# A change to a kernel

A Trainium2 kernel in Tile for eight cores. Each change is traced through the code before it is run; then its result is given, and at the end why.

## The inputs

From the reference program:

~~~python
kernel_name = 'mk_xattn_ffn_d1_seqx_r2_95a615'
~~~

The reference program's inputs, by name, type and shape, before any split over the cores:

~~~text
x: bfloat16 [1, 4096, 512]
ctx_1024: bfloat16 [1, 3202, 512]
L0_xattn_Wq: bfloat16 [512, 512]
L0_xattn_bq: bfloat16 [512]
L0_xattn_Wk: bfloat16 [512, 512]
L0_xattn_bk: bfloat16 [512]
L0_xattn_Wv: bfloat16 [512, 512]
L0_xattn_bv: bfloat16 [512]
L0_xattn_Wo: bfloat16 [512, 512]
L0_xattn_bo: bfloat16 [512]
L0_ffn_W_enc: bfloat16 [512, 1024]
L0_ffn_b_enc: bfloat16 [1024]
L0_ffn_W_s2c: bfloat16 [1024, 64]
L0_ffn_b_s2c: bfloat16 [64]
L0_ffn_Wr: bfloat16 [64, 8]
L0_ffn_br: bfloat16 [8]
L0_ffn_W1: bfloat16 [8, 64, 512]
L0_ffn_b1: bfloat16 [8, 512]
L0_ffn_W2: bfloat16 [8, 512, 64]
L0_ffn_b2: bfloat16 [8, 64]
L0_ffn_W_c2s: bfloat16 [64, 1024]
L0_ffn_b_c2s: bfloat16 [1024]
L0_ffn_W_dec: bfloat16 [1024, 512]
L0_ffn_b_dec: bfloat16 [512]
L0_ffn_ln_g: bfloat16 [512]
L0_ffn_ln_b: bfloat16 [512]
~~~

## The kernel

This version passes the check below.

~~~python
from concourse import mybir, bass
from concourse.masks import make_identity
BF = mybir.dt.bfloat16
F32 = mybir.dt.float32
ALU = mybir.AluOpType
ACTF = mybir.ActivationFunctionType
AX = mybir.AxisListType
SCALE = 32.0 ** -0.5
EPS = 1e-5
SH0, SH1, SH2 = 25.0, 38.0, 52.0
def input_shard_spec():
    return {}
def kernel(tc, ins, outs):
    nc = tc.nc
    out = outs[0]
    x, ctx = ins["x"], ins["ctx_1024"]
    W = {k.split("_", 2)[2]: ins[k] for k in ins if k.startswith("L0_")}
    with (
        tc.sbuf_pool(name="cst", bufs=1) as cst,
        tc.sbuf_pool(name="wk", bufs=2) as wk,
        tc.sbuf_pool(name="wf", bufs=2) as wf,
        tc.sbuf_pool(name="big", bufs=3) as big,
        tc.sbuf_pool(name="pp", bufs=4) as pp,
        tc.psum_pool(name="pS", bufs=3) as pS,
        tc.psum_pool(name="pX", bufs=1) as pX,
        tc.psum_pool(name="pO", bufs=1) as pO,
    ):
        build(tc, nc, out, x, ctx, W, cst, wk, wf, big, pp, pS, pX, pO)
def build(tc, nc, out, x, ctx, W, cst, wk, wf, big, pp, pS, pX, pO):
    V, A, G, T = nc.vector, nc.scalar, nc.gpsimd, nc.tensor
    MT = mybir.EngineType
    def mk(name, shape, dt=BF):
        return cst.tile(shape, dt, name=name)
    ident = mk("ident", [128, 128])
    wn = {}
    WT = {n: mk(f"{n}T", [128, 4, 512]) for n in ("Wk", "Wq", "Wv", "Wo")}
    def load_w(n, eng):
        wn[n] = big.tile([128, 4, 512], BF, name=f"{n}n", tag="big")
        eng.dma_start(out=wn[n][:], in_=W[n].rearrange("(m p) i -> p m i", p=128))
    man = tc.manual_schedule(engines={MT.PE, MT.Activation, MT.DVE, MT.Pool, MT.SP})
    man.__enter__()
    load_w("Wk", nc.scalar)
    pid = nc.sync.partition_id()
    xt = [mk(f"xt{t}", [128, 512]) for t in range(4)]
    ct = [mk(f"ct{t}", [128, 512]) for t in range(4)]
    def load_x(t):
        for b2 in range(2):
            nc.sync.dma_start(out=xt[t][64 * b2:64 * b2 + 64, :], in_=x[0, bass.ds(1024 * t + 512 * b2 + 64 * pid, 64), :])
    def load_c(t):
        if t < 3:
            nc.sync.dma_start(out=ct[t][:], in_=ctx[0, bass.ds(1024 * t + 128 * pid, 128), :])
        else:
            nc.sync.dma_start(out=ct[3][0:16, :], in_=ctx[0, bass.ds(3072 + 16 * pid, 16), :])
            nc.sync.dma_start(out=ct[3][16:18, :], in_=ctx[0, 3200:3202, :])
    def row1(ap):
        return ap.rearrange("(o n) -> o n", o=1)
    def bcast(t_, ap, n):
        nc.sync.dma_start(out=t_[:], in_=row1(ap[:]).broadcast_to([128, n]))
    load_x(0)
    load_c(0)
    e0 = mk("e0", [128, 512])
    V.memset(e0[:], 0.0)
    wrm = pX.tile([128, 512], F32, name="wrm", tag="XY")
    def warm(n):
        for _ in range(n):
            T.matmul(wrm[:], lhsT=e0[:, 128:256], rhs=e0[:], start=True, stop=True)
    one1 = mk("one1", [128, 1])
    V.memset(one1[:], 1.0)
    one1e = mk("one1e", [128, 1])
    A.activation(one1e[:], one1[:], ACTF.Exp, bias=-1.0)
    load_w("Wq", nc.scalar)
    ident_build(nc, ident)
    brow = {}
    for n in ("bk", "bq"):
        brow[n] = wf.tile([1, 512], BF, name=n + "r", tag="xn2" if n == "bk" else "xT2")
        nc.sync.dma_start(out=brow[n][:], in_=row1(W[n][:]))
    load_w("Wv", nc.sync)
    bvb = mk("bvb", [128, 512])
    bcast(bvb, W["bv"], 512)
    load_c(1)
    load_x(1)
    ones = mk("ones", [128, 32])
    V.memset(ones[:], 1.0)
    ones25 = mk("ones25", [128, 32])
    V.memset(ones25[:], 0.0)
    V.memset(ones25[0:2, :], 1.0)
    nhalf = mk("nhalf", [128, 1], F32)
    V.memset(nhalf[:], -0.5)
    stat = mk("stat", [128, 4], F32)
    msk = mk("msk", [128, 2, 64])
    G.memset(msk[:], 1.0)
    G.affine_select(msk[:].rearrange("p a (R i) -> p a R i", R=2), msk[:].rearrange("p a (R i) -> p a R i", R=2),
                    pattern=[[32, 2], [64, 2], [1, 32]], compare_op=ALU.is_ge, fill=0.0, base=0, channel_multiplier=-1)
    wenc = mk("wenc", [128, 4, 1024])
    ws2c = mk("ws2c", [128, 8, 64])
    w1a = mk("w1a", [65, 8, 512])
    w2 = mk("w2", [128, 32, 64])
    wc2s = mk("wc2s", [65, 1024])
    wdec = mk("wdec", [128, 8, 512])
    wra = mk("wra", [65, 8])
    bs2c = mk("bs2c", [64, 1])
    bs2cf = mk("bs2cf", [64, 1], F32)
    bob, gb, lbb = mk("bob", [128, 512]), mk("gb", [128, 512]), mk("lbb", [128, 512])
    rows = {n: mk(n, [128, ln]) for n, ln in (("benc", 1024), ("b2r", 512), ("bdec", 512))}
    gate_t = mk("gate_t", [128, 8])
    def late_loads():
        for t_ in rows.values():
            G.memset(t_[:], 0.0)
        sy = nc.sync
        load_w("Wo", sy)
        sy.dma_start(out=wenc[:], in_=W["W_enc"].rearrange("(k p) n -> p k n", p=128))
        load_c(2)
        load_x(2)
        sy.dma_start(out=rows["benc"][0:1, :], in_=row1(W["b_enc"][:]))
        sy.dma_start(out=ws2c[:], in_=W["W_s2c"].rearrange("(k p) n -> p k n", p=128))
        sy.dma_start(out=bs2c[:], in_=W["b_s2c"][:].rearrange("(n o) -> n o", o=1), allow_slow_non_contiguous=True)
        bcast(bob, W["bo"], 512)
        sy.dma_start(out=wra[0:64], in_=W["Wr"][:, :])
        sy.dma_start(out=wra[64:65], in_=row1(W["br"][:]))
        sy.dma_start(out=w1a[0:64], in_=W["W1"].rearrange("e m n -> m e n"))
        sy.dma_start(out=w1a[64:65], in_=W["b1"].rearrange("(o e) n -> o e n", o=1))
        sy.dma_start(out=w2[:], in_=W["W2"].rearrange("e (k p) n -> p (e k) n", p=128))
        sy.dma_start(out=rows["b2r"][0:1, :], in_=row1(W["b2"].rearrange("e m -> (e m)")))
        sy.dma_start(out=wc2s[0:64], in_=W["W_c2s"][:, :])
        sy.dma_start(out=wc2s[64:65], in_=row1(W["b_c2s"][:]))
        sy.dma_start(out=wdec[:], in_=W["W_dec"].rearrange("(k p) n -> p k n", p=128))
        sy.dma_start(out=rows["bdec"][0:1, :], in_=row1(W["b_dec"][:]))
        bcast(gb, W["ln_g"], 512)
        bcast(lbb, W["ln_b"], 512)
        load_x(3)
        load_c(3)
    evc = [0]
    def wtrans(n, eng=None):
        if n == "Wo":
            wop = big.tile([128, 4, 512], BF, name="wop", tag="big")
            for m in range(4):
                for h in range(2):
                    G.tensor_copy(wop[:, m, :].rearrange("p (a R c h) -> p h R a c", a=4, R=8, h=2)[:, h],
                                  wn[n][:, m, :].rearrange("p (R h a c) -> p h R a c", R=8, a=4, h=2)[:, h])
            yield 0.0, 0.0, 5.0
        for k in range(4):
            if n == "Wo":
                ps = pO.tile([128, 512], BF, name="ps_wt", tag="o")
            else:
                ps = pS.tile([128, 512], BF, name="ps_wt", tag="S")
            for m in range(4):
                src = wop if n == "Wo" else wn[n]
                T.transpose(ps[:, 128 * m:128 * m + 128], src[:, m, 128 * k:128 * k + 128], ident[:])
            o, i = WT[n][:, k, :], ps[:]
            if n in ("Wq", "Wk"):
                o = o.rearrange("p (m S c) -> p S m c", m=4, S=8)
                i = i.rearrange("p (S m c) -> p S m c", m=4, S=8)
            if n != "Wo" and k % 2:
                A.activation(o, i, ACTF.Copy)
            else:
                V.tensor_copy(o, i)
            yield 0.3, 0.6, 0.0
    bT = {n: mk(n + "T", [128, 4], F32) for n in ("bk", "bq")}
    def bias_t(n):
        bp = wf.tile([1, 512], BF, name=n + "p", tag="yg" if n == "bk" else "on")
        V.tensor_copy(bp[:].rearrange("p (m S c) -> p S m c", m=4, S=8), brow[n][:].rearrange("p (S m c) -> p S m c", m=4, S=8))
        ps = pO.tile([128, 4], F32, name="ps_b", tag="o")
        for m in range(4):
            T.matmul(ps[:, m:m + 1], lhsT=bp[:, 128 * m:128 * m + 128], rhs=one1[0:1, 0:1], start=(m == 0), stop=(m == 3), skip_group_check=True)
        V.tensor_copy(bT[n][:], ps[:])
    QT = [mk(f"QT{t}", [128, 2, 8, 32]) for t in range(4)]
    KT = [mk(f"KT{t}", [128, 8, 128 if t < 3 else 18]) for t in range(4)]
    VT = [mk(f"VT{t}", [128, 8, 64]) for t in range(3)] + [mk("VT3", [128, 64])]
    V25r = mk("V25r", [2, 8, 64])
    KT25 = mk("KT25", [128, 128])
    KT24 = mk("KT24", [128, 8, 16])
    V25 = mk("V25", [128, 64])
    V.memset(KT25[:], 0.0)
    V.memset(V25[:], 0.0)
    OR = [mk(f"OR{t}", [128, 4, 128]) for t in range(4)]
    LR = [mk(f"LR{t}", [128, 4, 128], F32) for t in range(4)]
    GT = [nc.dram_tensor(f"GT{t}", [8, 128, 512], BF) for t in range(3)] + [mk("GT3", [128, 8, 512])]
    shared = [t_[:] for t_ in (*QT, *KT, *VT, V25r, *OR, *LR, GT[3])] + [GT[t][:, :, :] for t in range(3)]
    def ln_stats(src, nm):
        st = wk.tile([128, 6], F32, name="st", tag="st")
        V.bn_stats(st[:], src)
        mv = wk.tile([128, 2], F32, name="mv", tag="mv" + nm)
        V.bn_aggr(mv[:], st[:])
        ve = wk.tile([128, 1], F32, name="ve", tag="ve")
        V.tensor_scalar(ve[:], mv[:, 1:2], EPS, None, ALU.add)
        rs = wk.tile([128, 1], F32, name="rs", tag="rs" + nm)
        G.tensor_tensor(rs[:], ve[:], nhalf[:], ALU.pow)
        return mv, rs
    win = [False]
    def transp(src, n, dst, pool, tag):
        if win[0]:
            pool, tag = pS, "S"
        ps = pool.tile([128, 4, 128], BF, name="ps_t", tag=tag)
        for k in range(4):
            T.transpose(ps[:, k, 0:n], src[0:n, 128 * k:128 * k + 128], ident[0:n, 0:n])
        V.tensor_copy(dst[:, :, 0:n], ps[:, :, 0:n])
    with tc.collective(replica_groups=[list(range(8))], shared_outs=shared, sems=16) as cc:
        sem_i = [0]
        def exchange(items):
            sem = cc.sems[sem_i[0]]
            sem_i[0] += 1
            tot = 0
            for o, i, pat, kind in items:
                sz = {"sizes": {"a": 4, "c": 8}} if "(a c) (S f)" in pat else {}
                tot += cc.remote_dma_broadcast_einops(o, i, remote_sem=sem, **{kind: pat}, **sz)
            cc.wait_inc(sem, tot, acquire=[it[0] for it in items])
        PQ = "R (S c) a f -> S (a c) R f"
        class Qkv:
            def __init__(self, t):
                self.t, self.nk = t, (128 if t < 3 else 18)
                self.early = t == 0
            def ps(self, shape, dt, nm):
                if self.early:
                    return pS.tile(shape, dt, name=nm, tag="S")
                return pO.tile(shape, dt, name=nm, tag="o")
            def c_t(self):
                self.cT = wk.tile([128, 4, 128], BF, name="cT", tag="cT")
                transp(ct[self.t], self.nk, self.cT, pO, "o")
            def k_mm(self):
                nk = self.nk
                self.ks = wk.tile([128, 4, 128], BF, name="ks", tag="ks")
                ps = self.ps([128, 4, 128], F32, "ps_k")
                for m in range(4):
                    for k in range(4):
                        T.matmul(ps[:, m, 0:nk], lhsT=WT["Wk"][:, k, 128 * m:128 * m + 128], rhs=self.cT[:, k, 0:nk],
                                 start=(m == 0 and k == 0), stop=(m == 3 and k == 3), skip_group_check=True)
                V.tensor_tensor(self.ks[:, :, 0:nk], ps[:, :, 0:nk], bT["bk"][:].unsqueeze(2).broadcast_to([128, 4, nk]), ALU.add)
            def ln(self):
                t = self.t
                mv, rs = ln_stats(xt[t][:], "q")
                self.xn = wk.tile([128, 512], BF, name="xn", tag="xn")
                V.tensor_scalar(self.xn[:], xt[t][:], mv[:, 0:1], rs[:], ALU.subtract, ALU.mult)
            def x_t(self):
                self.xT = wk.tile([128, 4, 128], BF, name="xT", tag="xT")
                transp(self.xn, 128, self.xT, pO, "o")
            def q_mm(self):
                self.qs = wk.tile([128, 4, 128], BF, name="qs", tag="qs")
                ps = self.ps([128, 4, 128], F32, "ps_q")
                for m in range(4):
                    for k in range(4):
                        T.matmul(ps[:, m, :], lhsT=WT["Wq"][:, k, 128 * m:128 * m + 128], rhs=self.xT[:, k, :],
                                 start=(m == 0 and k == 0), stop=(m == 3 and k == 3), skip_group_check=True)
                V.tensor_tensor(self.qs[:], ps[:], bT["bq"][:].unsqueeze(2).broadcast_to([128, 4, 128]), ALU.add)
            def v_mm(self):
                nk = self.nk
                self.vs = wk.tile([128, 512], BF, name="vs", tag="vs")
                ps = self.ps([128, 512], F32, "ps_v")
                for k in range(4):
                    T.matmul(ps[0:nk, :], lhsT=self.cT[:, k, 0:nk], rhs=WT["Wv"][:, k, :], start=(k == 0), stop=(k == 3))
                V.tensor_tensor(self.vs[0:nk, :], ps[0:nk, :], bvb[0:nk, :], ALU.add)
            def q_items(self):
                t = self.t
                return [(QT[t][64 * par:64 * par + 64, b], self.qs[:, :, 64 * b + 32 * par:64 * b + 32 * par + 32], PQ, "rearrange")
                        for b in range(2) for par in range(2)]
            def k_items(self):
                t = self.t
                return [(KT[t][64 * par:64 * par + 64], self.ks[:, :, 0:self.nk], PQ, "rearrange") for par in range(2)]
            def v_items(self):
                t = self.t
                if t < 3:
                    return [(VT[t][:], self.vs[:], "R p (S f) -> S p R f", "rearrange")]
                return [(VT[3][:], self.vs[0:16, :], "R p (S f) -> S (R p) f", "rearrange"),
                        (V25r[:], self.vs[16:18, :], "R p (S f) -> S p R f", "rearrange")]
            def steps(self, early=False):
                if not early:
                    self.c_t()
                    self.ln()
                    yield 0.3, 0.6, 0.7
                self.k_mm()
                yield 1.05, 0.9, 1.0, "w"
                self.x_t()
                yield 0.3, 0.6, 0.7
                self.q_mm()
                yield 1.05, 0.9, 0.3
                self.v_mm()
                exchange(self.k_items() + self.q_items() + self.v_items())
                yield 1.05, 0.9, 0.3
        def klhs(j, v):
            p = slice(32 * v, 32 * v + 32)
            if j == 25:
                return KT25[p, :]
            if j == 24:
                return KT24[p].rearrange("p R k -> p (R k)")
            return KT[j // 8][p, j % 8, :]
        def vlhs(j, h):
            f = slice(32 * h, 32 * h + 32)
            if j == 25:
                return V25[:, f]
            if j == 24:
                return VT[3][:, f]
            return VT[j // 8][:, j % 8, f]
        def prep24():
            V.tensor_copy(KT24[:], KT[3][:, :, 0:16])
            V.tensor_copy(KT25[:, 0:2], KT[3][:, 0, 16:18])
            V.tensor_copy(V25[0:2, :], V25r[:, 0, :])
        def qk_exp(b, chunks):
            t, q0 = b // 2, 256 * (b % 2)
            P = pp.tile([128, 2, 2, 512], BF, name="P", tag="P")
            Qf = QT[t][:].rearrange("p b R i -> p (b R i)")
            S = [pS.tile([128, 2, 512], F32, name=f"S{par}", tag="S") for par in range(2)]
            ncol = chunks[-1][2] + 256 - chunks[-1][1]
            for j, c0, o0, _m in chunks:
                n = 256 - c0
                for par in range(2):
                    for h in range(2):
                        v = 2 * par + h
                        T.matmul(S[par][:, h, o0:o0 + n], lhsT=klhs(j, v), rhs=Qf[32 * v:32 * v + 32, q0 + c0:q0 + 256],
                                 start=True, stop=True, skip_group_check=True)
            for par in range(2):
                if b == 0 and chunks[0][0] == 0:
                    A.activation(P[:, par, :, 0:64], S[par][:, :, 0:64], ACTF.Exp, bias=-SH0, scale=SCALE)
                    A.activation(P[:, par, :, 64:ncol], S[par][:, :, 64:ncol], ACTF.Exp, bias=-SH1, scale=SCALE)
                else:
                    A.activation(P[:, par, :, 0:ncol], S[par][:, :, 0:ncol], ACTF.Exp, bias=-(SH1 if b == 0 else SH2), scale=SCALE)
            for j, c0, o0, m_ in chunks:
                if m_:
                    V.tensor_tensor(P[:, :, :, o0:o0 + 64], P[:, :, :, o0:o0 + 64], msk[:].unsqueeze(2).broadcast_to([128, 2, 2, 64]), ALU.mult)
            return P
        def av(XY, P, chunks, first, last):
            for ci, (j, c0, o0, _m) in enumerate(chunks):
                n = 256 - c0
                st = first and ci == 0
                sp = last and ci == len(chunks) - 1
                on = ones25 if j == 25 else ones
                for q in range(4):
                    h = q % 2
                    T.matmul(XY[32 * q:32 * q + 32, :, c0:256], lhsT=(vlhs(j, h) if q < 2 else on[:]),
                             rhs=P[:, :, h, o0:o0 + n], start=st, stop=sp, skip_group_check=True)
        def groups_of(b):
            groups = []
            nf = min(4 * b, 24)
            for j in range(0, nf, 2):
                groups.append([(j, 0, 0, False), (j + 1, 0, 256, False)])
            if b < 6:
                groups.append([(4 * b, 0, 0, True), (4 * b + 1, 64, 256, True), (4 * b + 3, 192, 448, True)])
                groups.append([(4 * b + 2, 128, 0, True)])
            elif b == 6:
                groups.append([(24, 0, 0, True), (25, 64, 256, True)])
            else:
                groups.append([(24, 0, 0, False), (25, 0, 256, False)])
            return groups
        bufs = {}
        def evac(b, XY):
            t, b2 = b // 2, b % 2
            if b2 == 0:
                bufs[t] = (wk.tile([64, 8, 2, 2, 32], BF, name="os", tag="os"), wk.tile([128, 8, 2, 2, 32], F32, name="ls", tag="ls"))
            os_, ls_ = bufs[t]
            V.tensor_copy(os_[:, :, b2], XY[0:64].rearrange("p a (s i) -> p s a i", s=8))
            if b == 7:
                A.activation(ls_[64:128, :, b2], XY[64:128].rearrange("p a (s i) -> p s a i", s=8), ACTF.Copy)
            else:
                V.tensor_copy(ls_[64:128, :, b2], XY[64:128].rearrange("p a (s i) -> p s a i", s=8))
            if b2 == 1:
                PO = "R (a c) (S f) -> S (R c) a f"
                items = [(OR[t][h:128:2], os_[32 * h:32 * h + 32].rearrange("p s b a i -> p (s b a i)"), PO, "rearrange") for h in range(2)]
                items += [(LR[t][h:128:2], ls_[64 + 32 * h:96 + 32 * h].rearrange("p s b a i -> p (s b a i)"), PO, "rearrange") for h in range(2)]
                exchange(items)
        def ffn(t, tail=False):
            pcnt = [0]
            def ps1(shape, dt, nm):
                if tail or win[0]:
                    return pS.tile(shape, dt, name=nm, tag="S")
                return pO.tile(shape, dt, name=nm, tag="o")
            xb = wf.tile([128, 512], F32, name="xb", tag="xb")
            G.tensor_tensor(xb[:], xt[t][:], bob[:], ALU.add)
            rl = wf.tile([128, 128], F32, name="rl", tag="rl")
            on = wf.tile([128, 4, 128], BF, name="on", tag="on")
            V.reciprocal(rl[:], LR[t][:, 0])
            V.tensor_tensor(on[:], OR[t][:], rl[:].unsqueeze(1).broadcast_to([128, 4, 128]), ALU.mult)
            yield 0.0, 0.0, 2.2
            ps = ps1([128, 512], F32, "ps_o")
            for k in range(4):
                T.matmul(ps[:], lhsT=on[:, k, :], rhs=WT["Wo"][:, k, :], start=(k == 0), stop=(k == 3))
            x1 = wf.tile([128, 512], F32, name="x1", tag="x1")
            V.tensor_tensor(x1[:], ps[:], xb[:], ALU.add)
            mv, rs = ln_stats(x1[:], "f")
            xn = wf.tile([128, 512], BF, name="xn2", tag="xn2")
            V.tensor_scalar(xn[:], x1[:], mv[:, 0:1], rs[:], ALU.subtract, ALU.mult)
            G.tensor_tensor(x1[:], x1[:], lbb[:], ALU.add)
            jk = wf.tile([128, 128], F32, name="jk", tag="jk")
            V.scalar_tensor_tensor(jk[:], LR[t][:, 0], 1e-5, rl[:],
                                   ALU.mult, ALU.add, accum_out=stat[:, t:t + 1])
            yield 1.05, 1.0, 4.0, "w"
            xT = wf.tile([128, 4, 128], BF, name="xT2", tag="xT2")
            transp(xn, 128, xT, pS if tail else pO, "S" if tail else "o")
            yield 0.3, 0.6, 0.7
            def sigm(ps, sg, hf):
                th = wf.tile([128, 4, 128], BF, name="th", tag="th")
                A.activation(th[:], ps[:], ACTF.Tanh, scale=0.5)
                V.tensor_scalar(sg[:, 4 * hf:4 * hf + 4], th[:], 0.5, 0.5, ALU.mult, ALU.add)
            sg = wf.tile([128, 8, 128], BF, name="sge", tag="sge")
            for hf in range(2):
                ps = ps1([128, 4, 128], F32, "ps_e")
                for m4 in range(4):
                    m = 4 * hf + m4
                    for k in range(4):
                        T.matmul(ps[:, m4, :], lhsT=wenc[:, k, 128 * m:128 * m + 128], rhs=xT[:, k, :],
                                 start=(m4 == 0 and k == 0), stop=False, skip_group_check=True)
                    T.matmul(ps[:, m4, :], lhsT=rows["benc"][:, 128 * m:128 * m + 128], rhs=e0[:, 0:128], start=False, stop=(m4 == 3), skip_group_check=True)
                sigm(ps, sg, hf)
                yield 1.35, -1, -1, "w" if hf else None
            ps = ps1([64, 128], F32, "ps_s")
            for m in range(8):
                T.matmul(ps[:], lhsT=ws2c[:, m, :], rhs=sg[:, m, :], start=(m == 0), stop=(m == 7))
            ca = wf.tile([65, 128], BF, name="ca", tag="ca")
            V.memset(ca[64:65, :], 1.0)
            V.tensor_scalar(ca[0:64, :], ps[:], bs2cf[:], None, ALU.add)
            yield 0.55, 0.6, 0.8
            pr = ps1([128, 8], F32, "ps_r")
            T.matmul(pr[:], lhsT=ca[:], rhs=wra[:], start=True, stop=True)
            lg = wf.tile([128, 8], F32, name="lg", tag="lg")
            V.tensor_copy(lg[:], pr[:])
            hs = big.tile([128, 8, 512], BF, name="hs", tag="big")
            def w1(e):
                ph = ps1([128, 4, 128], F32, "ps_h")
                for m in range(4):
                    T.matmul(ph[:, m, :], lhsT=w1a[:, e, 128 * m:128 * m + 128], rhs=ca[:],
                             start=(m == 0), stop=(m == 3), skip_group_check=True)
                if tail and e % 2:
                    A.activation(hs[:, e, :], ph[:].rearrange("p m f -> p (m f)"), ACTF.Relu)
                else:
                    V.tensor_scalar(hs[:, e, :], ph[:].rearrange("p m f -> p (m f)"), 0.0, None, ALU.max)
            m8 = wf.tile([128, 8], F32, name="m8", tag="m8")
            V.max(m8[:], lg[:])
            ex = wf.tile([128, 8], F32, name="ex", tag="ex")
            V.tensor_scalar(ex[:], lg[:], m8[:, 0:1], None, ALU.subtract)
            yield 0.1, 0.5, 0.0, "w"
            g8 = wf.tile([128, 8], F32, name="g8", tag="g8")
            sm = wf.tile([128, 1], F32, name="sm", tag="sm")
            for e in range(8):
                w1(e)
                if e == 2:
                    A.activation(ex[:], ex[:], ACTF.Exp)
                if e == 4:
                    V.scalar_tensor_tensor(g8[:], lg[:], m8[:, 1:2], ex[:], ALU.is_ge, ALU.mult, accum_out=sm[:])
                    V.reciprocal(sm[:], sm[:])
                    V.tensor_scalar(g8[:], g8[:], sm[:], None, ALU.mult)
                yield 0.3, 0.85, 0.0, "w" if e < 7 else None
            py = ps1([128, 8, 64], F32, "ps_y")
            T.matmul(py[:], lhsT=e0[:, 0:128], rhs=rows["b2r"][:], start=True, stop=False, skip_group_check=True)
            for e in range(8):
                for m in range(4):
                    T.matmul(py[:, e, :], lhsT=hs[:, e, 128 * m:128 * m + 128], rhs=w2[:, 4 * e + m, :],
                             start=False, stop=(e == 7 and m == 3), skip_group_check=True)
                if e in (2, 5):
                    yield 0.55, None, 0.0
            yg = wf.tile([128, 8, 64], BF, name="yg", tag="yg")
            V.tensor_tensor(yg[:], py[:], g8[:].unsqueeze(2).broadcast_to([128, 8, 64]), ALU.mult)
            yield 0.45, 0.9, 1.1, "w"
            pe_ = ps1([64, 128], F32, "ps_eo")
            for e in range(8):
                T.matmul(pe_[:], lhsT=yg[:, e, :], rhs=ident[:], start=(e == 0), stop=(e == 7))
            ea = wf.tile([65, 128], BF, name="ea", tag="ea")
            V.memset(ea[64:65, :], 1.0)
            V.tensor_copy(ea[0:64, :], pe_[:])
            yield 0.55, 0.5, 0.7
            sg = wf.tile([128, 8, 128], BF, name="sgc", tag="sgc")
            for hf in range(2):
                ps = ps1([128, 4, 128], F32, "ps_c")
                for m4 in range(4):
                    m = 4 * hf + m4
                    T.matmul(ps[:, m4, :], lhsT=wc2s[:, 128 * m:128 * m + 128], rhs=ea[:],
                             start=(m4 == 0), stop=(m4 == 3), skip_group_check=True)
                sigm(ps, sg, hf)
                yield 0.3, -1, -1
            pd = ps1([128, 512], F32, "ps_d")
            T.matmul(pd[:], lhsT=e0[:, 0:128], rhs=rows["bdec"][:], start=True, stop=False)
            for m in range(8):
                T.matmul(pd[:], lhsT=sg[:, m, :], rhs=wdec[:, m, :], start=False, stop=(m == 7))
                if m in (2, 5):
                    yield 0.85, None, 0.0
            if not tail:
                dd = wf.tile([128, 512], F32, name="dd", tag="dd")
                V.tensor_copy(dd[:], pd[:])
                pd = dd
            mv, rs = ln_stats(pd[:], "d")
            dg = wf.tile([128, 512], F32, name="dg", tag="dg")
            V.scalar_tensor_tensor(dg[:], pd[:], mv[:, 0:1], gb[:], ALU.subtract, ALU.mult)
            ot = wf.tile([128, 512], BF, name="ot", tag="ot")
            V.scalar_tensor_tensor(ot[:], dg[:], rs[:], x1[:], ALU.mult, ALU.add)
            yield 0.8, 0.95, 3.9
            if t < 3:
                exchange([(GT[t][:, :, :], ot[:], "R p f -> S R p f", "repeat")])
            else:
                exchange([(GT[t][:], ot[:], "R p f -> S p R f", "repeat")])
            for b2 in range(2):
                r0 = 1024 * t + 512 * b2
                if t < 3:
                    nc.sync.dma_start(out=out[0, r0:r0 + 512, :].rearrange("(R r) f -> R r f", R=8), in_=GT[t][:, 64 * b2:64 * b2 + 64, :])
                else:
                    nc.sync.dma_start(out=out[0, r0:r0 + 512, :].rearrange("(R r) f -> r R f", R=8), in_=GT[t][64 * b2:64 * b2 + 64])
            yield 0.0, 0.0, 0.0
        def run(g):
            for _ in g:
                pass
        q0 = Qkv(0)
        warm(7)
        run(wtrans("Wk"))
        q0.c_t()
        bias_t("bk")
        q0.k_mm()
        exchange(q0.k_items())
        q0.ln()
        warm(2)
        run(wtrans("Wq"))
        q0.x_t()
        bias_t("bq")
        q0.q_mm()
        exchange(q0.q_items())
        run(wtrans("Wv"))
        q0.v_mm()
        exchange(q0.v_items())
        q1 = Qkv(1)
        q1.c_t()
        q1.ln()
        V.tensor_copy(e0[0:1, 0:128], one1[0:1, 0:1].broadcast_to([1, 128]))
        man.__exit__(None, None, None)
        tc.no_sync_barrier()
        late_loads()
        slots = [(b, gi, ch) for b in range(8) for gi, ch in enumerate(groups_of(b))]
        first_slot = {}
        for i, (b, gi, ch) in enumerate(slots):
            if gi == 0:
                first_slot[b] = i
        NS = len(slots)
        jobs = [
            [q1.steps(True), 0, 0.0],
            [wtrans("Wo"), 2, 0.0],
            [Qkv(2).steps(), first_slot[2] + 1, 0.0],
            [ffn(0), first_slot[2] + 3, 0.0, None, None],
            [Qkv(3).steps(), first_slot[4] + 1, 0.0],
            [ffn(1), first_slot[4] + 3, 0.0, None, None],
            [ffn(2), first_slot[6] + 3, 0.0, None, None],
        ]
        for jb in jobs:
            jb.extend([None] * (5 - len(jb)))
        jobs[6][4] = jobs[3]
        clk = {"pe": 0.0, "act": 0.0, "bank": 0.0}
        held = [None]
        def step(job):
            r = next(job[0], None)
            if r is None:
                print("job", jobs.index(job), "done", clk)
                job[0] = None
                held[0] = None
                return
            pe, hold, rdy = r[:3]
            job[3] = r[3] if len(r) > 3 else None
            clk["pe"] += pe
            if win[0]:
                job[2] = clk["pe"] + rdy
                return
            held[0] = job if hold is None else None
            if hold == -1:
                clk["act"] = max(clk["act"], clk["pe"]) + 0.5
                clk["bank"] = clk["act"] + 0.2
                job[2] = clk["act"] + 0.6
            else:
                if hold is not None:
                    clk["bank"] = clk["pe"] + hold
                job[2] = clk["pe"] + rdy
        def live(job, i):
            return job[0] is not None and i >= job[1] and (job[4] is None or job[4][0] is None)
        def side(i, limit, s_free=None):
            while clk["pe"] < limit:
                best = None
                for job in jobs:
                    if live(job, i) and (held[0] is job or held[0] is None):
                        at = max(job[2], clk["pe"], 0.0 if held[0] is job else clk["bank"])
                        if at < limit and (best is None or at < best[0] - 0.25):
                            best = (at, job)
                if best is None:
                    break
                clk["pe"] = best[0]
                step(best[1])
            if s_free is not None and held[0] is None:
                for job in jobs:
                    if live(job, i) and job[3] == "w" and job[2] <= max(clk["pe"], s_free):
                        clk["pe"] = max(clk["pe"], s_free)
                        win[0] = True
                        step(job)
                        win[0] = False
                        break
        prev = None
        XYs = {}
        e_prev = (0.0, 0.0)
        man = tc.manual_schedule(engines={MT.PE, MT.Activation})
        man.__enter__()
        for i, (b, gi, ch) in enumerate(slots):
            if b == 6 and gi == 0:
                prep24()
            P = qk_exp(b, ch)
            ncol = ch[-1][2] + 256 - ch[-1][1]
            nqk = sum(256 - c[1] for c in ch)
            clk["pe"] = max(clk["pe"], e_prev[0]) + 0.12 + nqk / 1950.0
            h = 0.06 + 2 * ncol / 1200.0
            s0 = max(clk["act"], clk["pe"])
            clk["act"] = s0 + 2 * h
            e_cur = (s0 + h, s0 + 2 * h)
            side(i, e_prev[1] - 0.2, e_prev[1])
            if prev is not None:
                pb, pgi, pch, pP, pl = prev
                if pgi == 0:
                    XYs[pb] = pX.tile([128, 2, 256], F32, name="XY", tag="XY")
                av(XYs[pb], pP, pch, pgi == 0, pl)
                clk["pe"] = max(clk["pe"], e_prev[1]) + 0.12 + 2 * sum(256 - c[1] for c in pch) / 1950.0
                if pl:
                    evac(pb, XYs[pb])
            e_prev = e_cur
            side(i, e_cur[1] - 0.55)
            last = i + 1 == NS or slots[i + 1][0] != b
            prev = (b, gi, ch, P, last)
            if i == 2:
                V.tensor_copy(bs2cf[:], bs2c[:])
        print("LEFT", [k for k, jb in enumerate(jobs) if jb[0] is not None], clk)
        pb, pgi, pch, pP, pl = prev
        av(XYs[pb], pP, pch, False, True)
        evac(pb, XYs[pb])
        for job in jobs:
            if job[0] is not None:
                n = 0
                for _ in job[0]:
                    n += 1
                print("left", n)
        wrm2 = pX.tile([128, 512], F32, name="wrm2", tag="XY")
        def warm2(n):
            for _ in range(n):
                T.matmul(wrm2[:], lhsT=e0[:, 128:256], rhs=e0[:], start=True, stop=True)
        g3 = ffn(3, True)
        next(g3)
        warm2(20)
        next(g3)
        warm2(12)
        run(g3)
        man.__exit__(None, None, None)
def ident_build(nc, ident):
    make_identity(nc, ident[:])
~~~

## The check

Each version is built for the chip and then run in the instruction-level simulator with its race detector on. The run must end, and the outputs must be finite and agree with the reference within bounds. A version can fail by a data race, a semaphore race, a deadlock, NaN or inf, wrong values, a read of memory that it has not written, or a refusal by the build. The simulator fills memory that was never written with NaN and refuses most reads of bytes that still belong to an earlier tile. Tile gives a tile its slot at its first write; tiles of one tag take their slots in the order in which the code first writes them, while other ready work may be reordered; a deadlock over slots is found when the kernel is built.

## Change 1, to the kernel above

~~~diff
--- before.py
+++ after.py
@@ -137,7 +137,7 @@
                 for h in range(2):
                     G.tensor_copy(wop[:, m, :].rearrange("p (a R c h) -> p h R a c", a=4, R=8, h=2)[:, h],
                                   wn[n][:, m, :].rearrange("p (R h a c) -> p h R a c", R=8, a=4, h=2)[:, h])
-            yield 0.0, 0.0, 5.0
+            yield 0.0, 0.0, 5.0, 0.35
         for k in range(4):
             if n == "Wo":
                 ps = pO.tile([128, 512], BF, name="ps_wt", tag="o")
@@ -154,7 +154,7 @@
                 A.activation(o, i, ACTF.Copy)
             else:
                 V.tensor_copy(o, i)
-            yield 0.3, 0.6, 0.0
+            yield 0.35, 0.6, 0.0, 0.35
     bT = {n: mk(n + "T", [128, 4], F32) for n in ("bk", "bq")}
     def bias_t(n):
         bp = wf.tile([1, 512], BF, name=n + "p", tag="yg" if n == "bk" else "on")
@@ -224,6 +224,8 @@
                     for k in range(4):
                         T.matmul(ps[:, m, 0:nk], lhsT=WT["Wk"][:, k, 128 * m:128 * m + 128], rhs=self.cT[:, k, 0:nk],
                                  start=(m == 0 and k == 0), stop=(m == 3 and k == 3), skip_group_check=True)
+                    if m == 1:
+                        yield 0.5, None, 0.0, 0.5
                 V.tensor_tensor(self.ks[:, :, 0:nk], ps[:, :, 0:nk], bT["bk"][:].unsqueeze(2).broadcast_to([128, 4, nk]), ALU.add)
             def ln(self):
                 t = self.t
@@ -240,6 +242,8 @@
                     for k in range(4):
                         T.matmul(ps[:, m, :], lhsT=WT["Wq"][:, k, 128 * m:128 * m + 128], rhs=self.xT[:, k, :],
                                  start=(m == 0 and k == 0), stop=(m == 3 and k == 3), skip_group_check=True)
+                    if m == 1:
+                        yield 0.5, None, 0.0, 0.5
                 V.tensor_tensor(self.qs[:], ps[:], bT["bq"][:].unsqueeze(2).broadcast_to([128, 4, 128]), ALU.add)
             def v_mm(self):
                 nk = self.nk
@@ -247,6 +251,8 @@
                 ps = self.ps([128, 512], F32, "ps_v")
                 for k in range(4):
                     T.matmul(ps[0:nk, :], lhsT=self.cT[:, k, 0:nk], rhs=WT["Wv"][:, k, :], start=(k == 0), stop=(k == 3))
+                    if k == 1:
+                        yield 0.5, None, 0.0, 0.5
                 V.tensor_tensor(self.vs[0:nk, :], ps[0:nk, :], bvb[0:nk, :], ALU.add)
             def q_items(self):
                 t = self.t
@@ -265,16 +271,16 @@
                 if not early:
                     self.c_t()
                     self.ln()
-                    yield 0.3, 0.6, 0.7
-                self.k_mm()
-                yield 1.05, 0.9, 1.0, "w"
+                    yield 0.3, 0.6, 0.7, 0.5
+                yield from self.k_mm()
+                yield 0.5, 0.9, 1.0, "w", 0.3
                 self.x_t()
-                yield 0.3, 0.6, 0.7
-                self.q_mm()
-                yield 1.05, 0.9, 0.3
-                self.v_mm()
+                yield 0.3, 0.6, 0.7, 0.5
+                yield from self.q_mm()
+                yield 0.5, 0.9, 0.3, 0.5
+                yield from self.v_mm()
                 exchange(self.k_items() + self.q_items() + self.v_items())
-                yield 1.05, 0.9, 0.3
+                yield 0.5, 0.9, 0.3, 0.3
         def klhs(j, v):
             p = slice(32 * v, 32 * v + 32)
             if j == 25:
@@ -367,10 +373,12 @@
             on = wf.tile([128, 4, 128], BF, name="on", tag="on")
             V.reciprocal(rl[:], LR[t][:, 0])
             V.tensor_tensor(on[:], OR[t][:], rl[:].unsqueeze(1).broadcast_to([128, 4, 128]), ALU.mult)
-            yield 0.0, 0.0, 2.2
+            yield 0.0, 0.0, 2.2, 0.55
             ps = ps1([128, 512], F32, "ps_o")
             for k in range(4):
                 T.matmul(ps[:], lhsT=on[:, k, :], rhs=WT["Wo"][:, k, :], start=(k == 0), stop=(k == 3))
+                if k == 1 and not tail:
+                    yield 0.55, None, 0.0, 0.55
             x1 = wf.tile([128, 512], F32, name="x1", tag="x1")
             V.tensor_tensor(x1[:], ps[:], xb[:], ALU.add)
             mv, rs = ln_stats(x1[:], "f")
@@ -380,10 +388,10 @@
             jk = wf.tile([128, 128], F32, name="jk", tag="jk")
             V.scalar_tensor_tensor(jk[:], LR[t][:, 0], 1e-5, rl[:],
                                    ALU.mult, ALU.add, accum_out=stat[:, t:t + 1])
-            yield 1.05, 1.0, 4.0, "w"
+            yield 0.55, 1.0, 4.0, "w", 0.3
             xT = wf.tile([128, 4, 128], BF, name="xT2", tag="xT2")
             transp(xn, 128, xT, pS if tail else pO, "S" if tail else "o")
-            yield 0.3, 0.6, 0.7
+            yield 0.3, 0.6, 0.7, 0.45
             def sigm(ps, sg, hf):
                 th = wf.tile([128, 4, 128], BF, name="th", tag="th")
                 A.activation(th[:], ps[:], ACTF.Tanh, scale=0.5)
@@ -397,15 +405,20 @@
                         T.matmul(ps[:, m4, :], lhsT=wenc[:, k, 128 * m:128 * m + 128], rhs=xT[:, k, :],
                                  start=(m4 == 0 and k == 0), stop=False, skip_group_check=True)
                     T.matmul(ps[:, m4, :], lhsT=rows["benc"][:, 128 * m:128 * m + 128], rhs=e0[:, 0:128], start=False, stop=(m4 == 3), skip_group_check=True)
+                    if m4 < 3 and not tail:
+                        yield 0.38, None, 0.0, 0.4
                 sigm(ps, sg, hf)
-                yield 1.35, -1, -1, "w" if hf else None
+                if hf:
+                    yield 0.38, -1, -1, "w", 0.55
+                else:
+                    yield 0.38, -1, -1, 0.4
             ps = ps1([64, 128], F32, "ps_s")
             for m in range(8):
                 T.matmul(ps[:], lhsT=ws2c[:, m, :], rhs=sg[:, m, :], start=(m == 0), stop=(m == 7))
             ca = wf.tile([65, 128], BF, name="ca", tag="ca")
             V.memset(ca[64:65, :], 1.0)
             V.tensor_scalar(ca[0:64, :], ps[:], bs2cf[:], None, ALU.add)
-            yield 0.55, 0.6, 0.8
+            yield 0.55, 0.6, 0.8, 0.1
             pr = ps1([128, 8], F32, "ps_r")
             T.matmul(pr[:], lhsT=ca[:], rhs=wra[:], start=True, stop=True)
             lg = wf.tile([128, 8], F32, name="lg", tag="lg")
@@ -424,7 +437,7 @@
             V.max(m8[:], lg[:])
             ex = wf.tile([128, 8], F32, name="ex", tag="ex")
             V.tensor_scalar(ex[:], lg[:], m8[:, 0:1], None, ALU.subtract)
-            yield 0.1, 0.5, 0.0, "w"
+            yield 0.1, 0.5, 0.0, "w", 0.35
             g8 = wf.tile([128, 8], F32, name="g8", tag="g8")
             sm = wf.tile([128, 1], F32, name="sm", tag="sm")
             for e in range(8):
@@ -435,25 +448,28 @@
                     V.scalar_tensor_tensor(g8[:], lg[:], m8[:, 1:2], ex[:], ALU.is_ge, ALU.mult, accum_out=sm[:])
                     V.reciprocal(sm[:], sm[:])
                     V.tensor_scalar(g8[:], g8[:], sm[:], None, ALU.mult)
-                yield 0.3, 0.85, 0.0, "w" if e < 7 else None
+                if e < 7:
+                    yield 0.35, 0.85, 0.0, "w", 0.35
+                else:
+                    yield 0.35, 0.85, 0.0, 0.5
             py = ps1([128, 8, 64], F32, "ps_y")
             T.matmul(py[:], lhsT=e0[:, 0:128], rhs=rows["b2r"][:], start=True, stop=False, skip_group_check=True)
             for e in range(8):
                 for m in range(4):
                     T.matmul(py[:, e, :], lhsT=hs[:, e, 128 * m:128 * m + 128], rhs=w2[:, 4 * e + m, :],
                              start=False, stop=(e == 7 and m == 3), skip_group_check=True)
-                if e in (2, 5):
-                    yield 0.55, None, 0.0
+                if e in (1, 3, 5):
+                    yield 0.45, None, 0.0, 0.45
             yg = wf.tile([128, 8, 64], BF, name="yg", tag="yg")
             V.tensor_tensor(yg[:], py[:], g8[:].unsqueeze(2).broadcast_to([128, 8, 64]), ALU.mult)
-            yield 0.45, 0.9, 1.1, "w"
+            yield 0.45, 0.9, 1.1, "w", 0.55
             pe_ = ps1([64, 128], F32, "ps_eo")
             for e in range(8):
                 T.matmul(pe_[:], lhsT=yg[:, e, :], rhs=ident[:], start=(e == 0), stop=(e == 7))
             ea = wf.tile([65, 128], BF, name="ea", tag="ea")
             V.memset(ea[64:65, :], 1.0)
             V.tensor_copy(ea[0:64, :], pe_[:])
-            yield 0.55, 0.5, 0.7
+            yield 0.55, 0.5, 0.7, 0.35
             sg = wf.tile([128, 8, 128], BF, name="sgc", tag="sgc")
             for hf in range(2):
                 ps = ps1([128, 4, 128], F32, "ps_c")
@@ -462,13 +478,13 @@
                     T.matmul(ps[:, m4, :], lhsT=wc2s[:, 128 * m:128 * m + 128], rhs=ea[:],
                              start=(m4 == 0), stop=(m4 == 3), skip_group_check=True)
                 sigm(ps, sg, hf)
-                yield 0.3, -1, -1
+                yield 0.35, -1, -1, 0.35 if hf == 0 else 0.5
             pd = ps1([128, 512], F32, "ps_d")
             T.matmul(pd[:], lhsT=e0[:, 0:128], rhs=rows["bdec"][:], start=True, stop=False)
             for m in range(8):
                 T.matmul(pd[:], lhsT=sg[:, m, :], rhs=wdec[:, m, :], start=False, stop=(m == 7))
-                if m in (2, 5):
-                    yield 0.85, None, 0.0
+                if m in (0, 2, 4, 6):
+                    yield 0.55, None, 0.0, 0.55
             if not tail:
                 dd = wf.tile([128, 512], F32, name="dd", tag="dd")
                 V.tensor_copy(dd[:], pd[:])
@@ -478,7 +494,7 @@
             V.scalar_tensor_tensor(dg[:], pd[:], mv[:, 0:1], gb[:], ALU.subtract, ALU.mult)
             ot = wf.tile([128, 512], BF, name="ot", tag="ot")
             V.scalar_tensor_tensor(ot[:], dg[:], rs[:], x1[:], ALU.mult, ALU.add)
-            yield 0.8, 0.95, 3.9
+            yield 0.3, 0.95, 3.9, 0.0
             if t < 3:
                 exchange([(GT[t][:, :, :], ot[:], "R p f -> S R p f", "repeat")])
             else:
@@ -498,17 +514,17 @@
         run(wtrans("Wk"))
         q0.c_t()
         bias_t("bk")
-        q0.k_mm()
+        run(q0.k_mm())
         exchange(q0.k_items())
         q0.ln()
         warm(2)
         run(wtrans("Wq"))
         q0.x_t()
         bias_t("bq")
-        q0.q_mm()
+        run(q0.q_mm())
         exchange(q0.q_items())
         run(wtrans("Wv"))
-        q0.v_mm()
+        run(q0.v_mm())
         exchange(q0.v_items())
         q1 = Qkv(1)
         q1.c_t()
@@ -534,6 +550,7 @@
         ]
         for jb in jobs:
             jb.extend([None] * (5 - len(jb)))
+            jb.append(0.3)
         jobs[6][4] = jobs[3]
         clk = {"pe": 0.0, "act": 0.0, "bank": 0.0}
         held = [None]
@@ -545,7 +562,8 @@
                 held[0] = None
                 return
             pe, hold, rdy = r[:3]
-            job[3] = r[3] if len(r) > 3 else None
+            job[3] = len(r) > 3 and r[3] == "w"
+            job[5] = r[-1] if len(r) > 3 else 0.3
             clk["pe"] += pe
             if win[0]:
                 job[2] = clk["pe"] + rdy
@@ -567,7 +585,7 @@
                 for job in jobs:
                     if live(job, i) and (held[0] is job or held[0] is None):
                         at = max(job[2], clk["pe"], 0.0 if held[0] is job else clk["bank"])
-                        if at < limit and (best is None or at < best[0] - 0.25):
+                        if at + job[5] <= limit and (best is None or at < best[0] - 0.25):
                             best = (at, job)
                 if best is None:
                     break
@@ -575,7 +593,7 @@
                 step(best[1])
             if s_free is not None and held[0] is None:
                 for job in jobs:
-                    if live(job, i) and job[3] == "w" and job[2] <= max(clk["pe"], s_free):
+                    if live(job, i) and job[3] and job[2] <= max(clk["pe"], s_free):
                         clk["pe"] = max(clk["pe"], s_free)
                         win[0] = True
                         step(job)
@@ -597,7 +615,7 @@
             s0 = max(clk["act"], clk["pe"])
             clk["act"] = s0 + 2 * h
             e_cur = (s0 + h, s0 + 2 * h)
-            side(i, e_prev[1] - 0.2, e_prev[1])
+            side(i, e_prev[1] + 0.3, e_prev[1])
             if prev is not None:
                 pb, pgi, pch, pP, pl = prev
                 if pgi == 0:
@@ -607,7 +625,7 @@
                 if pl:
                     evac(pb, XYs[pb])
             e_prev = e_cur
-            side(i, e_cur[1] - 0.55)
+            side(i, e_cur[1] - 0.25)
             last = i + 1 == NS or slots[i + 1][0] != b
             prev = (b, gi, ch, P, last)
             if i == 2:
@@ -616,7 +634,7 @@
         pb, pgi, pch, pP, pl = prev
         av(XYs[pb], pP, pch, False, True)
         evac(pb, XYs[pb])
-        for job in jobs:
+        for job in ([held[0]] if held[0] is not None else []) + jobs:
             if job[0] is not None:
                 n = 0
                 for _ in job[0]:
~~~

### Trace

1. The diff in order.
 - `wtrans` yields gain a fourth number.
 - `k_mm`, `q_mm` and `v_mm` gain a mid-accumulation `yield` and become generators. They touch PSUM tag `o` in `pO` (tag `S` for `q0`).
 - `steps` uses `yield from`.
 - `ffn` splits `ps_o`, `ps_e`, `ps_y` and `ps_d` at new points; several of these are guarded by `not tail`.
 - `run(...)` wraps the three `q0` calls.
 - Each job gets an index 5, filled by `step` from `r[-1]`.
 - `side` tests `at + job[5] <= limit`, and its two limits become `+0.3` and `-0.25`.
 - The leftover loop runs the held job first.
 - No shape, semaphore or DMA is altered.

2. Generator calls. Is a converted method still called plainly anywhere, so that its body never runs? The callers are `run(q0.k_mm())`, `run(q0.q_mm())`, `run(q0.v_mm())` and three `yield from` lines. `run` is defined above them. No plain call is left.

3. Tuple decoding. Can `r[-1]` be the string `"w"`, so that `at + job[5]` raises an error? The `"w"` yields come after `k_mm`, after `ps_o`, at `hf` 1, after `ex`, for `w1` with e<7, and after `yg`. All now carry a number behind `"w"`. The last `yield 0.0, 0.0, 0.0` has three items, giving 0.3. `jb.append(0.3)` follows the padding to five, so index 5 exists for all seven jobs.

4. Held bank. `pO` has one slot. Can another job first-write tag `o` while an accumulation is paused there? A mid yield has hold `None`, so `held[0] = job if hold is None else None` locks out the others in `side`, and the window branch asks for `held[0] is None`. In a window, `step` returns before it sets `held`, so a windowed step ending at a mid yield would lose the lock. The steps after `"w"` are `x_t`, the `xn` transpose, `ps_s`, `w1(e)` and `pe_`. Each of them evacuates before its next yield. The split accumulations follow non-`"w"` yields, e7 included (`0.35, 0.85, 0.0, 0.5`). None of them starts in a window.

5. Accumulation. A paused group is interleaved with QK or AV matmuls. The Trainium skill's PSUM page says `first_mm` clears bits over its own bank and quadrants. `pS` takes 3×2 banks, `XY` one and `pO` one: eight, all distinct. The paused group's bits survive.

6. Program-order deadline. `qk_exp` of b=2 reads `QT[1]`, written by job 0's `exchange`; if slot 6 were traced before it, the read would precede the write. The slot firsts are 0, 2, 6, 12, 20, 30, 42, 55 (68 slots). A 512-column slot adds 0.383 for QK, 0.645 for AV and 1.827 on `act`.
 - Slot 0: pe 0.383, limit 1.959. Both K halves run, pe 1.383, ready at 2.383.
 - Slot 1: 2.383+0.3 exceeds 2.509; nothing runs.
 - Slot 2: the window runs `x_t`. Later job 1 makes its Pool copies at 3.788, then the first Q half runs to 4.737; 5.237 exceeds 4.813, so the job stays held.
 - Slot 3: the second Q half runs to 6.265, bank 7.165.
 - Slot 4: the first V half runs to 8.091; 8.591 exceeds 8.523, held.
 - Slot 5: limit 8.773+0.3=9.073; 8.277+0.5=8.777 fits. The second V half and `exchange` are traced.
 This is one slot before the first read, with about 0.3 to spare.

7. `WT["Wo"]` before `ffn(0)`. Job 1's four transposes come at slot 6 (two), slot 7 (one) and slot 8 (one, 13.334+0.35=13.684 within 13.865). `ffn(0)` goes live at slot 9 and reaches `ps_o` at slot 15.

8. `Qkv(2)` must be traced before slot 20. Its first step comes at slot 8, K at 9 and 10, `x_t` at 10, both Q halves at 12, the first V half at 13, and the second with `exchange` at slot 14 (23.985 against 24.084). Had that last test failed, later slots below 20 would remain.

9. `Qkv(3)` must be traced before slot 42, where `prep24` reads `KT[3]` and b=6 reads `QT[3]`. It goes live at 21 and competes with `ffn(0)`, which wins ties by list order. Its first step fits at slot 21 (bank 36.710 against the sigmoid's ready time 37.110). K runs at slot 24 behind the second sigmoid. `w1` fills 26 to 30 and `ps_y` 30 and 31. `x_t` fits at 33 (58.923 within 58.982), Q at 34 and V with `exchange` at 36. Five whole slots remain, and `ffn(1)` stands behind it in the list.

10. `ffn` inputs. `OR[0]`/`LR[0]` are exchanged in `evac` of b=1 (traced at slot 6), b=3 at slot 20, b=5 at slot 42. The starts are 9, 23 and 45. Job 6 waits for job 3, so at most two `ffn` bodies are open against `wf` bufs 2. `hs` has three `big` slots.

11. Leftovers. If the slots end with a paused job, would another job's `o` tile wait behind it on PE for ever? The list starts with `held[0]`, which runs to its end and frees the slot first. Its second visit finds an exhausted generator, n=0. Job 6 stays after job 3.

12. Tail. `ffn(3, True)` uses `pS`. The `ps_o` split is off (`not tail`), so the two `next(g3)` calls stop where they stopped before. The other yields are merely consumed by `run(g3)`.

13. Semaphores: 3 exchanges for `q0`, 3 for the other `Qkv`, 4 in `evac`, 4 in `ffn` make 14 of 16. Each has its own semaphore, and the clock model does not use the core id, so every core traces one order.

14. Forecast. The riskiest access is b=2's read of `QT[1]` at slot 6, closed by `side(i, e_prev[1] + 0.3, e_prev[1])` letting the last V half run at slot 5. The second is the paused `pO` bank, closed by `held[0]` and the reordered leftover loop. No fault was found; the remaining doubt is the hand-run clock.

Verdict before the run: it passes the check (chance of passing: 87 in 100).

### Result

The version passed the check.

## Why change 1 passed

A near version deadlocked:

~~~text
concourse.bass_interp.DeadlockException: Deadlock detected!
Tile ea_3195 (needed by I-3196, InstMemset from kernel.py::470) is waiting for a slot of tag 'ea' (without tag= or offset=, a tile's tag is its name) of pool 'wf' (bufs=2); all of that tag's slots are held by ea_2638, ea_2912.
Tile ps_c_2724 (needed by I-2725, InstMatmult from kernel.py::478) is waiting for a slot of tag 'o' of pool 'pO' (bufs=1); all of that tag's slots are held by ps_e_2693.
If the tiles on a line above must be live at the same time, raise bufs= for their tag or give some of them another tag.
[cut]
~~~

From that version to this one:

~~~diff
--- before.py
+++ after.py
@@ -616,5 +616,5 @@
             clk["act"] = s0 + 2 * h
             e_cur = (s0 + h, s0 + 2 * h)
-            side(i, e_prev[1] + 0.1, e_prev[1])
+            side(i, e_prev[1] + 0.3, e_prev[1])
             if prev is not None:
                 pb, pgi, pch, pP, pl = prev
@@ -626,5 +626,5 @@
                     evac(pb, XYs[pb])
             e_prev = e_cur
-            side(i, e_cur[1] - 0.42)
+            side(i, e_cur[1] - 0.25)
             last = i + 1 == NS or slots[i + 1][0] != b
             prev = (b, gi, ch, P, last)
@@ -635,5 +635,5 @@
         av(XYs[pb], pP, pch, False, True)
         evac(pb, XYs[pb])
-        for job in jobs:
+        for job in ([held[0]] if held[0] is not None else []) + jobs:
             if job[0] is not None:
                 n = 0
~~~

The weakest place is the end of the slots. `ps_o`, `ps_e`, `ps_y`, `ps_d` and the `Qkv` sums now pause while holding the only slot of tag `o` in `pO` (bufs=1). Inside `side`, `held[0]` keeps other jobs out. The leftover loop never consulted it; it ran every job to its end in list order.

The near version shows the result: `ps_c_2724` waits for tag `o`, held by `ps_e_2693`. A sigmoid sum was begun, then another `ffn` wrote its `ps_c` matmul. PE is under `tc.manual_schedule`, so the matmuls finishing `ps_e` stood behind `ps_c`, and the slot could never be released. The blocked `ea_3195` is likely a consequence further down. The two jobs are not named; likely the paused `ffn(2)` behind `ffn(1)` in `jobs`.

Now `for job in ([held[0]] if held[0] is not None else []) + jobs:` finishes the paused job first, freeing the slot. The looser limits `+ 0.3` and `- 0.25` also change where jobs pause; either difference alone is not run. The rule comes from the message and the code: what the holder of a one-slot tag still has to run on the in-order engine must come there before the tag's next first write. In the kernel before the change, only `ps_y` and `ps_d` paused, and the list-order loop had no such guard; whether a job stood paused at its end is not shown.

On a chip. No chip run of this version is shown, and a pass in the simulator leaves that open.

The trace in hindsight. The forecast was right. Step 11 asked whether another job's `o` tile could wait behind a paused one and closed that with the `held[0]` entry at the head of the leftover loop; step 4 closed the same danger inside `side` and the windows. Steps 8 and 9 carry false clock figures, but their conclusions hold. Recounted: slot firsts to 55 with 68 slots, the clock of slots 0 to 8, eight PSUM banks, 14 exchanges of 16. By the code's clock the last test of step 8 is 23.927 against 24.026, not 23.985 against 24.084. In step 9 the bank is 36.455 against a ready time of 36.855, and `x_t` of `Qkv(3)` runs in the window of slot 32, since its `"w"` step is long ready there, not at slot 33. The exchanges still fall at slots 14 and 36, and the pass settles the deadlines for `QT`, `KT` and `VT` in the simulator.

To carry over. When a change lets a generator pause inside a PSUM accumulation that holds a one-slot tag, check every loop that advances the generators, the final drain included, for finishing the holder before another job writes that tag on the in-order engine.
